# A change to a kernel

A Trainium2 kernel in raw Bass. Each change is traced through the code before it is run; then its result is given, and at the end why.

## The inputs

From the reference program:

~~~python
kernel_name = 'mk_prb_d1_jaxref_r8_42e1d9'
~~~

The reference program's inputs, by name, type and shape:

~~~text
L0_attn_hidden_states: float32 [1, 1024, 512]
L0_attn_in_proj_w: float32 [18560, 512]
L0_attn_conv_w: float32 [10240, 1, 4]
L0_attn_conv_b: float32 [10240]
L0_attn_dt_bias: float32 [128]
L0_attn_A_log: float32 [128]
L0_attn_D: float32 [128]
L0_attn_norm_w: float32 [8192]
L0_attn_out_proj_w: float32 [512, 8192]
L0_ffn_weight: float32 [512, 512]
L0_ffn_bias: float32 [512]
L0_ffn_weight_scale: float32 [512, 16, 1]
L0_ffn_weight_zp: float32 [512, 16, 1]
~~~

## The kernel

This version passes the check below. Parts that the changes do not touch are left out, as marked.

~~~python
from contextlib import ExitStack
import concourse.bass as bass
from concourse import mybir
P = 128
F32 = mybir.dt.float32
F32R = mybir.dt.float32r
ALU = mybir.AluOpType
ACT = mybir.ActivationFunctionType
SEQ, HID = 1024, 512
HEADS, HEAD_DIM = 128, 64
GROUPS, STATE = 8, 128
INNER = HEADS * HEAD_DIM
GROUP_CH = INNER // GROUPS
CONV_DIM = INNER + 2 * GROUPS * STATE
PROJ = INNER + CONV_DIM + HEADS
TAPS = 4
EPS = 1e-5
QUANT_GROUP, QUANT_MAX = 32, 15.0
KT = HID // P
HALF = 512
CH = P
NCH = SEQ // CH
CPB = HALF // CH
PAIRS = INNER // P
PPG = PAIRS // GROUPS
Z0, X0 = 0, PAIRS
B0, C0 = 2 * PAIRS, 2 * PAIRS + GROUPS
DT0 = 2 * PAIRS + 2 * GROUPS
VEC = 66
NEG_ACS, DT, WD, DEC, DCOL, NCOL = 0, 16, 32, 48, 64, 65
# ... lines 31 to 36 stand in the diff
        def sb(name, shape, dt=F32):
            return ctx.enter_context(nc.sbuf_tensor(name, shape, dt))
        def sem(name):
            return ctx.enter_context(nc.semaphore(name))
        xn_hi = sb("xn_hi", [P, KT, SEQ], F32R)
        xn_lo = sb("xn_lo", [P, KT, SEQ], F32R)
# ... lines 43 to 45 left out
        wo_raw = sb("wo_raw", [P, HID])
        wo_hi = sb("wo_hi", [P, PPG * HID], F32R)
        wo_lo = sb("wo_lo", [P, PPG * HID], F32R)
        ys = sb("ys", [P, PPG * SEQ])
        y_hi = [sb(f"y_hi{s}", [P, 4, P], F32R) for s in range(2)]
        y_lo = [sb(f"y_lo{s}", [P, 4, P], F32R) for s in range(2)]
        acc = sb("acc", [P, SEQ // P, HID])
        xT = [sb(f"xT{s}", [P, SEQ]) for s in range(2)]
# ... lines 54 to 56 left out
        g_T = sb("g_T", [P, SEQ])
        vec = [sb(f"vec{s}", [P, VEC]) for s in range(2)]
        cpar = [sb(f"cpar{s}", [P, TAPS + 1]) for s in range(2)]
        acs_row = sb("acs_row", [MR + 4, SEQ], F32R)
        zs = sb("zs", [P, SEQ])
        yoff = sb("yoff", [P, SEQ])
        ysum = sb("ysum", [P, SEQ])
        ysq = sb("ysq", [P, SEQ])
        sqs = sb("sqs", [P, SEQ])
        em = sb("em", [P, 2, SEQ])
# ... lines 67 to 70 left out
        ident = sb("ident", [P, P])
        inv_raw = sb("inv_raw", [P, INV_W])
# ... lines 73 to 78 stand in the diff
        bn_out = sb("bn_out", [P, 8, 2])
        rs = sb("rs", [P, 5, 8])
        dpar = sb("dpar", [P, 2, PAIRS])
        te, tu = (t[:, :, :].rearrange("p c n -> p (c n)") for t in (xs, xw))
        tt = ys[:, 0:PAIRS * VEC]
        xn = ys[:, 0:8 * HID].rearrange("p (i k) -> p i k", i=8)
        ffn_st = [[ys[:, 4224 + (3 * s + j) * HID:4224 + (3 * s + j + 1) * HID] for j in range(3)] for s in range(2)]
        ps = ctx.enter_context(nc.psum_tensor("ps", [P, 8, HALF], F32))
        ps_a, ps_t, ps_n, ps_y = (ps[:, 2 * i:2 * i + 2, :] for i in range(4))
# ... lines 88 to 91 left out
        fa, ft, fn, fy = flat(ps_a), flat(ps_t), flat(ps_n), flat(ps_y)
        acs_d = nc.dram_tensor("acs_parts", [2, HEADS, SEQ], F32, kind="Internal").ap()
        inv_d = nc.dram_tensor("inverse_scales", [HID // QUANT_GROUP, HID], F32, kind="Internal").ap()
# ... lines 95 to 103 left out
        const_ready, mask_step, sel_ready = sem("const_ready"), sem("mask_step"), sem("sel_ready")
        ln_step, ln_root = sem("ln_step"), sem("ln_root")
        xn_turned, xn_hi_ready, xn_lo_ready = sem("xn_turned"), sem("xn_hi_ready"), sem("xn_lo_ready")
# ... lines 107 to 109 left out
        ffn_quant, ffn_round, ffn_deq = sem("ffn_quant"), sem("ffn_round"), sem("ffn_deq")
# ... lines 111 to 115 left out
        tap_first, taps, conv_done = sem("tap_first"), sem("taps"), sem("conv_done")
        b_turned, b_kept, g_done, g_kept = sem("b_turned"), sem("b_kept"), sem("g_done"), sem("g_kept")
        x_turned, xs_ready = sem("x_turned"), sem("xs_ready")
        row_spread, e_ready, ebc_ready = sem("row_spread"), sem("e_ready"), sem("ebc_ready")
        z_ready, states_ready, s_step = sem("z_ready"), sem("states_ready"), sem("s_step")
        m_ready, ydiag, yoff_done = sem("m_ready"), sem("ydiag"), sem("yoff_done")
        yoff_scaled, res_added = sem("yoff_scaled"), sem("res_added")
        y_summed, y_gated, y_squared, sq_added = sem("y_summed"), sem("y_gated"), sem("y_squared"), sem("sq_added")
        sqs_clear = sem("sqs_clear")
        wo_hi_ready, wo_lo_ready = sem("wo_hi_ready"), sem("wo_lo_ready")
# ... lines 126 to 131 stand in the diff
        def conv_no(g, p):
            return g * (PPG + 2) + p + 3
        block = ctx.enter_context(nc.Block())
        @block.sync
        def _(sp):
            x_tiles = x.rearrange("(i p) k -> p i k", p=P)
            for i in range(0, 8, 4):
                sp.dma_start(acc[:, i:i + 4, :], x_tiles[:, i:i + 4, :]).then_inc(x_in, 16)
            def load_w(slot, row, after=None):
                if after is not None:
                    sp.wait_ge(hi_ready[slot], after)
                    sp.wait_ge(lo_ready[slot], after)
                sp.dma_start(w_raw[slot][:, :], w_in[bass.ds(row * P, P), :]).then_inc(raw_in[slot], 16)
            def load_cpar(slot, row, after=None):
                if after is not None:
                    sp.wait_ge(conv_done, after)
                sp.dma_start(cpar[slot][:, :], conv_par[bass.ds(row * P, P), :]).then_inc(cpar_in[slot], 16)
            sp.dma_start(inv_raw[:, :], q_scale.rearrange("g (a o) -> (g a) o", o=INV_W)).then_inc(scale_in, 16)
            load_w(0, DT0)
            load_w(1, X0)
            sp.dma_start(dtb[:, 0:1], dt_bias).then_inc(par_in, 16)
            sp.dma_start(dtb[:, 1:2], a_log).then_inc(par_in, 16)
            for h in range(2):
                sp.dma_start(dpar[h * 64:h * 64 + 64, 0, :], d_pairs[h:h + 1, :].to_broadcast([64, PAIRS])).then_inc(par_in, 16)
            sp.dma_start(dpar[:, 1, :], norm_w).then_inc(par_in, 16)
            load_cpar(0, 0)
            load_cpar(1, PAIRS)
            sp.dma_start(wo_raw[:, :], b_ffn.to_broadcast([P, HID])).then_inc(bias_in, 16)
            sp.wait_ge(inv_ready, 1)
            sp.dma_start(inv_d.rearrange("g (a o) -> (g a) o", o=INV_W), inv_raw[:, :]).then_inc(inv_out, 16)
            sp.wait_ge(inv_out, 16)
            def load_ffn(kt):
                if kt >= 2:
                    sp.wait_ge(ffn_lo, kt - 1)
                w, s, z = ffn_st[kt % 2]
                inv = zs[:, (kt % 2) * HID:(kt % 2 + 1) * HID]
                sp.dma_start(w, w_ffn[kt * P:(kt + 1) * P, :]).then_inc(ffn_in[kt % 2], 16)
                for j in range(P // QUANT_GROUP):
                    r = kt * (P // QUANT_GROUP) + j
                    rows = slice(j * QUANT_GROUP, (j + 1) * QUANT_GROUP)
                    sp.dma_start(s[rows, :], q_scale[r:r + 1, :].to_broadcast([QUANT_GROUP, HID])).then_inc(ffn_in[kt % 2], 16)
                    sp.dma_start(inv[rows, :], inv_d[r:r + 1, :].to_broadcast([QUANT_GROUP, HID])).then_inc(ffn_in[kt % 2], 16)
                    sp.dma_start(z[rows, :], q_zp[r:r + 1, :].to_broadcast([QUANT_GROUP, HID])).then_inc(ffn_in[kt % 2], 16)
# ... lines 175 to 180 left out
            load_cpar(0, PAIRS + GROUPS, 1)
            sp.wait_ge(dt_step, 19)
            sp.dma_start(acs_d[0], wo_hi[:, 4 * HID:6 * HID].bitcast(F32)).then_inc(scratch_out, 16)
            sp.dma_start(acs_d[1], wo_lo[:, 4 * HID:6 * HID].bitcast(F32)).then_inc(scratch_out, 16)
            sp.wait_ge(vec_kept, 6)
            sp.dma_start(vec_d.rearrange("q p v -> p q v"), tt.rearrange("p (q v) -> p q v", v=VEC)).then_inc(scratch_out, 16)
            sp.wait_ge(scratch_out, 48)
            sp.wait_ge(bias_added, 8)
            with sp.Fori(0, GROUPS) as g:
                with sp.Fori(0, PPG // 2) as pp:
                    for par in range(2):
                        q = g * PPG + pp * 2 + par
                        p = pp * 2 + par
# ... lines 194 to 205 stand in the diff
                gn = (g + 1) % GROUPS
                load_w(1, gn + C0, slot_no(g, PPG))
                load_cpar(1, gn + PAIRS, conv_no(g, PPG) - 1)
                load_w(0, gn + B0, slot_no(g, PPG))
                load_cpar(0, gn + PAIRS + GROUPS, conv_no(g, PPG))
            load_w(1, X0, slot_no(GROUPS, 0))
            load_w(0, Z0, slot_no(GROUPS, 0))
            for i in range(8):
                sp.wait_ge(tile_added, 8 * (GROUPS - 1) + i + 1)
                sp.dma_start(out.rearrange("(i p) o -> p i o", p=P)[:, i, :], acc[:, i, :]).then_inc(out_done, 16)
            sp.wait_ge(out_done, 8 * 16)
        @block.gpsimd
        def _(pool):
            eng = nc.gpsimd
# ... lines 220 to 239 stand in the diff
                pool.wait_ge(raw_in[slot], (no + 1) * 16)
                pool.wait_ge(hi_ready[slot], no + 1)
                if not first:
                    pool.wait_ge(proj[slot], no * 2)
                eng.tensor_tensor(w_lo[slot][:, :], w_raw[slot][:, :], w_hi[slot][:, :].bitcast(F32),
                                  ALU.subtract).then_inc(lo_ready[slot], 1)
            split_lo(0, 0, True)
            split_lo(1, 0, True)
            def quantise(kt):
# ... lines 249 to 284 stand in the diff
                        q = g * PPG + pp * 2 + par
# ... lines 286 to 301 stand in the diff
                        ins.then_inc(y_squared, 1)
                        pool.wait_ge(y_squared, q + 1)
                        pool.wait_ge(sqs_clear, g + 1)
                        eng.tensor_tensor(sqs[:, :], sqs[:, :], ysq[:, :], ALU.add).then_inc(sq_added, 1)
                split_lo(0, slot_no(g, PPG) + 1)
                split_lo(1, slot_no(g, PPG) + 1)
        @block.scalar
        def _(act):
            eng = nc.scalar
            def split_hi(slot, no, first=False):
# ... lines 312 to 315 left out
                eng.activation(w_hi[slot][:, :], w_raw[slot][:, :], ACT.Copy).then_inc(hi_ready[slot], 1)
            def first_tap(dst, src, h, cp):
                eng.activation(dst[:, h * HALF:(h + 1) * HALF], src[:, h * HALF:(h + 1) * HALF], ACT.Identity,
                               bias=cp[:, TAPS:TAPS + 1], scale=cp[:, TAPS - 1:TAPS]).then_inc(tap_first, 1)
            def silu(dst, no):
                act.wait_ge(taps, (no + 1) * 6)
                eng.activation(dst[:, :], dst[:, :], ACT.Silu).then_inc(conv_done, 1)
            split_hi(0, 0, True)
# ... lines 324 to 343 stand in the diff
            act.wait_ge(dt_step, 2)
            eng.activation(te, em[:, 1, :], ACT.Exp, scale=-1.0).then_inc(dt_act, 1)
            act.wait_ge(par_in, 80)
            eng.activation(exp_a[:, :], dtb[:, 1:2], ACT.Exp).then_inc(dt_act, 1)
            act.wait_ge(dt_act, 1)
            eng.activation(yoff[:, :], te, ACT.Ln, bias=1.0).then_inc(dt_act, 1)
            act.wait_ge(dt_act, 3)
            eng.activation(ysq[:, :], yoff[:, :], ACT.Exp, scale=-1.0).then_inc(dt_act, 1)
# ... lines 352 to 362 left out
            for c in range(NCH):
                eng.activation(xs[:, c, :], em[:, 1, c * CH:(c + 1) * CH], ACT.Exp, scale=-1.0,
                               bias=em[:, 1, c * CH + CH - 1:c * CH + CH]).then_inc(dt_act, 1)
            eng.activation(dec_end[:, :], em[:, 1, CH - 1::CH], ACT.Exp).then_inc(dt_act, 1)
            round_ffn(2)
# ... lines 368 to 373 left out
            round_ffn(3)
            ffn_high(2)
            ffn_high(3)
            silu(b_T, 1)
            silu(c_T, 2)
# ... lines 379 to 384 stand in the diff
                        q = g * PPG + pp * 2 + par
                        p = pp * 2 + par
# ... lines 387 to 395 stand in the diff
                                                     bias=v[:, NEG_ACS + 2 * c + h:NEG_ACS + 2 * c + h + 1])
                            ins.then_inc(e_ready, 1)
                        def tap(half):
# ... lines 399 to 435 stand in the diff
                    first_tap(c_T, fn, h, cpar[0])
                split_hi(0, slot_no(g, PPG) + 1)
# ... lines 438 to 450 stand in the diff
        @block.vector
        def _(dve):
            eng = nc.vector
            def newton(src, eps, scale, step_sem, root_sem, base, roots):
                def step(ins, k):
                    ins.then_inc(step_sem, 1)
                    dve.wait_ge(step_sem, base + k)
                step(eng.tensor_scalar(rs[:, 0, :], src, scale, eps, ALU.mult, ALU.add), 1)
                step(eng.reciprocal(rs[:, 1, :], rs[:, 0, :]), 2)
                dve.wait_ge(root_sem, roots)
                step(eng.tensor_tensor(rs[:, 3, :], rs[:, 2, :], rs[:, 2, :], ALU.mult), 3)
                step(eng.tensor_tensor(rs[:, 3, :], rs[:, 3, :], rs[:, 0, :], ALU.mult), 4)
                step(eng.tensor_scalar(rs[:, 3, :], rs[:, 3, :], -0.5, 1.5, ALU.mult, ALU.add), 5)
                step(eng.tensor_tensor(rs[:, 4, :], rs[:, 3, :], rs[:, 2, :], ALU.mult), 6)
            def taps_of(dst, src, h, cp, no):
                dve.wait_ge(tap_first, no * 2 + h + 1)
                for k in range(1, TAPS):
                    lo = h * HALF + (k if h == 0 else 0)
                    hi = (h + 1) * HALF
                    eng.scalar_tensor_tensor(out=dst[:, lo:hi], in0=src[:, lo - k:hi - k], scalar=cp[:, TAPS - 1 - k:TAPS - k],
                                             in1=dst[:, lo:hi], op0=ALU.mult, op1=ALU.add).then_inc(taps, 1)
# ... lines 472 to 475 left out
            for i in range(8):
                dve.wait_ge(x_in, 32)
                eng.bn_stats(out=bn_raw[:, i, :], in_=acc[:, i, :]).then_inc(ln_step, 1)
            for i in range(8):
                dve.wait_ge(ln_step, i + 1 if i else 8)
                eng.bn_aggr(out=bn_out[:, i, :], in_=bn_raw[:, i, :]).then_inc(ln_step, 1)
# ... lines 482 to 520 left out
            for c in range(NCH):
                cs = slice(c * CH, (c + 1) * CH)
                eng.tensor_tensor_scan(em[:, 1, cs], ones[:, :], em[:, 0, cs], 0.0, ALU.mult, ALU.add).then_inc(dt_step, 1)
# ... lines 524 to 529 left out
            step(eng.tensor_tensor(tu, te, dt, ALU.mult))
# ... lines 531 to 533 left out
            for kind, scale in ((NEG_ACS, -1.0), (DT, 1.0), (WD, 1.0), (DEC, 1.0)):
                dve.wait_ge(vec_turned, kind // 16 + 1)
                eng.tensor_scalar(t3[:, :, kind:kind + 16].rearrange("p q (c h) -> p q c h", h=2),
                                  ft.rearrange("p (c q h) -> p q c h", c=NCH, h=2), scale, None, ALU.mult).then_inc(vec_kept, 1)
# ... lines 538 to 542 left out
                taps_of(c_T, fa, h, cpar[0], 2)
            for i in range(8):
# ... lines 545 to 563 stand in the diff
                        q = g * PPG + pp * 2 + par
                        p = pp * 2 + par
# ... lines 566 to 572 stand in the diff
                            for dst, kind in ((xs, DT), (xw, WD)):
                                w = v[:, kind + half * CPB * 2:kind + (half + 1) * CPB * 2]
                                ins = eng.tensor_tensor(dst[:, cs, :].rearrange("p c (h d) -> p (c h) d", h=2),
                                                        ps_t[:, half, :].rearrange("p (n d) -> p n d", d=HEAD_DIM),
                                                        w.unsqueeze(2).to_broadcast([P, CPB * 2, HEAD_DIM]), ALU.mult)
                            ins.then_inc(xs_ready, 1)
                        def scores(h):
                            dve.wait_ge(g_kept, g * 2 + 2)
                            dve.wait_ge(e_ready, q * 4 + 2 * h + 2)
                            eng.scalar_tensor_tensor(out=em[:, h, :], in0=em[:, h, :], scalar=1.0, in1=g_T[:, :],
                                                     op0=ALU.min, op1=ALU.mult).then_inc(m_ready, 1)
# ... lines 584 to 591 stand in the diff
                            if c == CPB:
                                dve.wait_ge(states_ready, q * 2 + 2)
                            for h in range(2):
                                hs = slice(h * HEAD_DIM, (h + 1) * HEAD_DIM)
                                dve.wait_ge(s_step, q * 13 + (1 if c == 1 else 2 * (c - 1) + h))
                                eng.scalar_tensor_tensor(out=st[:, c, hs], in0=st[:, c - 1, hs],
# ... lines 598 to 635 stand in the diff
            def project(dst, slot, no, halves=(0, 1), kts=range(KT)):
                if 0 in kts:
                    pe.wait_ge(hi_ready[slot], no + 1)
                    pe.wait_ge(lo_ready[slot], no + 1)
                for h in halves:
                    for kt in kts:
                        for n, (w, a) in enumerate(((w_hi, xn_hi), (w_hi, xn_lo), (w_lo, xn_hi))):
                            ins = eng.matmul(dst[:, h, :], w[slot][:, kt * P:(kt + 1) * P], a[:, kt, h * HALF:(h + 1) * HALF],
# ... lines 644 to 655 stand in the diff
                        c = half * CPB + k
                        ins = eng.matmul(ps_t[:, half, k * P:(k + 1) * P], b_T[:, c * CH:(c + 1) * CH],
                                         c_T[:, c * CH:(c + 1) * CH], start=True, stop=True)
                    ins.then_inc(g_done, 1)
            pe.wait_ge(const_ready, 2)
            for b in range(8):
                half, kt = divmod(b, KT)
                pe.wait_ge(ln_step, 22 + 4 * half + 4)
# ... lines 664 to 671 stand in the diff
            project(ps_a, 1, 1)
            def ffn_tile(i):
# ... lines 674 to 681 left out
                for kt in range(KT):
                    ks = slice(kt * HID, (kt + 1) * HID)
                    for a, w in ((xn_hi, wo_hi), (xn_hi, wo_lo), (xn_lo, wo_hi)):
                        ins = eng.matmul(ffn_ps(i), a[:, kt, i * P:(i + 1) * P], w[:, ks], start=(n == 0), stop=(n == 3 * KT - 1))
                        n += 1
                ins.then_inc(ffn_done, 1)
            pe.wait_ge(dt_step, 19)
            for kind in range(4):
# ... lines 690 to 693 left out
                for c in range(NCH):
                    dst = ft[:, c * P:(c + 1) * P]
                    if kind < 3:
                        src = (em[:, 1, c * CH:(c + 1) * CH], sqs[:, c * CH:(c + 1) * CH], xw[:, c, :])[kind]
                        ins = eng.transpose(dst, src, ident[:, :])
                    else:
                        ins = eng.matmul(dst, dec_end[:, c:c + 1].to_broadcast([P, P]), ident[:, :], start=True, stop=True)
                ins.then_inc(vec_turned, 1)
            for i in range(8):
# ... lines 703 to 711 stand in the diff
                        q = g * PPG + pp * 2 + par
# ... lines 713 to 719 stand in the diff
                            for k in range(CPB):
# ... lines 721 to 727 stand in the diff
                                pe.wait_ge(xs_ready, q * 2 + half + 1)
                            else:
                                pe.wait_ge(e_ready, q * 4 + 2 * (kind - 1) + half + 1)
                            eng.matmul(ps_t[:, half, :], sel[:, kind, :], acs_row[:, half * HALF:(half + 1) * HALF],
                                       start=True, stop=True).then_inc(row_spread, 1)
                        def new_states(chunks):
                            for c in chunks:
                                ins = eng.matmul(fn[:, c * CH:(c + 1) * CH], b_nat[:, c, :], xw[:, c, :], start=True, stop=True)
                            ins.then_inc(states_ready, 1)
                        def scores_x(h):
                            pe.wait_ge(m_ready, q * 2 + h + 1)
                            hs = slice(h * HEAD_DIM, (h + 1) * HEAD_DIM)
                            for c in range(NCH):
                                cs = slice(c * CH, (c + 1) * CH)
                                ins = eng.matmul(fy[hs, cs], xs[:, c, hs], em[:, h, cs], start=True, stop=True)
                            ins.then_inc(ydiag, 1)
                        pe.wait_ge(row_in, (q + 1) * 32)
# ... lines 745 to 759 stand in the diff
                        pe.wait_ge(s_step, q * 13 + 13)
                        for c in range(1, NCH):
                            ins = eng.matmul(fn[:, c * CH:(c + 1) * CH], st[:, c - 1, :], c_T[:, c * CH:(c + 1) * CH],
                                             start=True, stop=True)
# ... lines 764 to 795 stand in the diff
    from concourse import mybir as _mybir
# ... lines 797 to 824 left out
~~~

## The check

Each version is built for the chip and then run in the instruction-level simulator with its race detector on. The run must end, and the outputs must be finite and agree with the reference within bounds. A version can fail by a data race, a semaphore race, a deadlock, NaN or inf, wrong values, a read of memory that it has not written, or a refusal by the build. The simulator fills memory that was never written with NaN and refuses most reads of bytes that still belong to an earlier tile.

## Change 1, to the kernel above

~~~diff
--- before.py
+++ after.py
@@ -31,6 +31,7 @@
 MR = CH // 2
 FAR = -1e30
 INV_W = HID * HID // QUANT_GROUP // P
+START = 1
 ROUND = 12582912.0
 def mamba_ffn_kernel(nc, x, w_in, conv_par, dt_bias, a_log, d_pairs, norm_w, w_out, w_ffn, b_ffn, q_scale, q_zp, out):
     with ExitStack() as ctx:
@@ -73,6 +74,8 @@
         sel = sb("sel", [MR + 4, 3, P], F32R)
         ones = sb("ones", [P, CH])
         dtb = sb("dtb", [P, 2])
+        quant_bias = sb("quant_bias", [P, 2])
+        warm = sb("warm", [P, 1])
         exp_a = sb("exp_a", [P, 1])
         dec_end = sb("dec_end", [P, NCH])
         bn_raw = sb("bn_raw", [P, 8, 6])
@@ -126,6 +129,7 @@
         sq_done, rs_step, rs_root = sem("sq_done"), sem("rs_step"), sem("rs_root")
         y_hi_ready, y_lo_ready, y_used = sem("y_hi_ready"), sem("y_lo_ready"), sem("y_used")
         tile_added = sem("tile_added")
+        TURN_AT = 4
         HH = SEQ // P * 2
         def slot_no(g, p):
             return g * (PPG + 1) + p + 2
@@ -194,12 +198,12 @@
                         load_w(1, q + X0 + 1, slot_no(g, p))
                         load_w(0, q + Z0, slot_no(g, p))
                         load_cpar((1 + par) % 2, (q + 1), conv_no(g, p) - 1)
-                        sp.wait_ge(res_added, q)
+                        sp.wait_ge(res_added, START + q)
                         sp.dma_start(vec[par][:, :], vec_d.rearrange("q p v -> (q p) v")[bass.ds(q * P, P), :]).then_inc(vec_in[par], 16)
-                        sp.wait_ge(wo_hi_ready, q)
-                        sp.wait_ge(wo_lo_ready, q)
+                        sp.wait_ge(wo_hi_ready, START + q)
+                        sp.wait_ge(wo_lo_ready, START + q)
                         sp.dma_start(wo_raw[:, :], w_out[bass.ds(q * P, P), :]).then_inc(wo_in, 16)
-                        sp.wait_ge(row_spread, q * 6)
+                        sp.wait_ge(row_spread, START + q * 6)
                         for part in range(2):
                             sp.dma_start(acs_row[MR + 2 * part:MR + 2 * part + 2, :].bitcast(F32),
                                          acs_d[part][bass.ds(q * 2, 2), :]).then_inc(row_in, 16)
@@ -220,20 +224,22 @@
             eng.memset(ident[:, :], 0.0).then_inc(mask_step, 1)
             eng.memset(mask[:, :], 1.0).then_inc(mask_step, 1)
             eng.memset(ones[:, :], 1.0).then_inc(mask_step, 1)
-            pool.wait_ge(mask_step, 3)
+            eng.memset(quant_bias[:, 0:1], -ROUND).then_inc(mask_step, 1)
+            eng.memset(quant_bias[:, 1:2], QUANT_MAX).then_inc(mask_step, 1)
+            pool.wait_ge(mask_step, 5)
             eng.affine_select(out=ident[:, :], in_=ident[:, :], compare_op=ALU.not_equal, fill=1.0, base=0,
                               pattern=[[-1, P]], channel_multiplier=1).then_inc(const_ready, 1)
             eng.affine_select(out=mask[:, :], in_=mask[:, :], compare_op=ALU.is_ge, fill=0.0, base=0,
                               pattern=[[1, CH]], channel_multiplier=-1).then_inc(const_ready, 1)
             eng.memset(b_T[0:MR, :], FAR).then_inc(mask_step, 1)
             eng.memset(c_T[0:MR, 0:P], 1.0).then_inc(mask_step, 1)
-            pool.wait_ge(mask_step, 5)
+            pool.wait_ge(mask_step, 7)
             far = b_T[0:MR, :].rearrange("p (c i) -> p c i", c=NCH)
             eng.affine_select(out=far, in_=far, compare_op=ALU.is_ge, fill=0.0, base=-1,
                               pattern=[[0, NCH], [-1, CH]], channel_multiplier=2).then_inc(const_ready, 1)
             eng.affine_select(out=c_T[0:MR, 0:P], in_=c_T[0:MR, 0:P], compare_op=ALU.is_ge, fill=0.0, base=0,
                               pattern=[[1, P]], channel_multiplier=-2).then_inc(mask_step, 1)
-            pool.wait_ge(mask_step, 6)
+            pool.wait_ge(mask_step, 8)
             eng.affine_select(out=c_T[0:MR, 0:P], in_=c_T[0:MR, 0:P], compare_op=ALU.is_ge, fill=0.0, base=1,
                               pattern=[[-1, P]], channel_multiplier=2).then_inc(const_ready, 1)
             def split_lo(slot, no, first=False):
@@ -249,36 +255,44 @@
                 w, s, z = ffn_st[kt % 2]
                 inv = zs[:, (kt % 2) * HID:(kt % 2 + 1) * HID]
                 pool.wait_ge(ffn_in[kt % 2], (kt // 2 + 1) * 13 * 16)
-                for k, ins in enumerate((lambda: eng.tensor_tensor(w, w, inv, ALU.mult), lambda: eng.tensor_tensor(w, w, z, ALU.add),
-                                         lambda: eng.tensor_scalar(w, w, 0.0, QUANT_MAX, ALU.max, ALU.min))):
-                    ins().then_inc(ffn_quant, 1)
-                    pool.wait_ge(ffn_quant, kt * 3 + k + 1)
+                eng.tensor_tensor(w, w, inv, ALU.mult).then_inc(ffn_quant, 1)
+                pool.wait_ge(ffn_quant, kt * 2 + 1)
+                eng.tensor_tensor(w, w, z, ALU.add).then_inc(ffn_quant, 1)
             def dequantise(kt):
                 w, s, z = ffn_st[kt % 2]
-                ks = slice(kt * HID, (kt + 1) * HID)
-                pool.wait_ge(ffn_round, kt * 2 + 2)
+                pool.wait_ge(ffn_round, kt * 4 + 4)
                 eng.tensor_tensor(w, w, z, ALU.subtract).then_inc(ffn_deq, 1)
                 pool.wait_ge(ffn_deq, kt * 2 + 1)
                 eng.tensor_tensor(w, w, s, ALU.mult).then_inc(ffn_deq, 1)
+            def ffn_low(kt):
+                w = ffn_st[kt % 2][0]
+                ks = slice(kt * HID, (kt + 1) * HID)
                 pool.wait_ge(ffn_hi, kt + 1)
                 pool.wait_ge(ffn_deq, kt * 2 + 2)
                 eng.tensor_tensor(wo_lo[:, ks], w, wo_hi[:, ks].bitcast(F32), ALU.subtract).then_inc(ffn_lo, 1)
             quantise(0)
             quantise(1)
             dequantise(0)
+            ffn_low(0)
+            split_lo(0, 1)
             dequantise(1)
-            split_lo(0, 1)
+            ffn_low(1)
             quantise(2)
             split_lo(1, 1)
             quantise(3)
             dequantise(2)
+            ffn_low(2)
             dequantise(3)
+            ffn_low(3)
             pool.wait_ge(ln_step, 30)
             pool.wait_ge(bias_in, 16)
             for i in range(8):
                 eng.tensor_tensor(acc[:, i, :], acc[:, i, :], wo_raw[:, :], ALU.add).then_inc(bias_added, 1)
             split_lo(1, 2)
             split_lo(0, 2)
+            nc.gpsimd.sem_inc(y_summed, START)
+            nc.gpsimd.sem_inc(y_gated, START)
+            nc.gpsimd.sem_inc(sq_added, START)
             with pool.Fori(0, GROUPS) as g:
                 with pool.Fori(0, PPG // 2) as pp:
                     for par in range(2):
@@ -286,16 +300,16 @@
                         p = pp * 2 + par
                         split_lo(1, slot_no(g, p) + 1)
                         split_lo(0, slot_no(g, p) + 1)
-                        pool.wait_ge(y_hi_ready, g * HH)
-                        pool.wait_ge(y_lo_ready, g * HH)
+                        pool.wait_ge(y_hi_ready, START + g * HH)
+                        pool.wait_ge(y_lo_ready, START + g * HH)
                         y = ys[:, bass.ds(p * SEQ, SEQ)]
-                        pool.wait_ge(res_added, q + 2)
+                        pool.wait_ge(res_added, START + q + 2)
                         eng.tensor_tensor(ysum[:, CH:], ysum[:, CH:], yoff[:, CH:], ALU.add).then_inc(y_summed, 1)
-                        pool.wait_ge(y_summed, q + 1)
-                        pool.wait_ge(z_ready, q * 2 + 2)
+                        pool.wait_ge(y_summed, START + q + 1)
+                        pool.wait_ge(z_ready, START + q * 2 + 2)
                         eng.tensor_tensor(y, ysum[:, :], zs[:, :], ALU.mult).then_inc(y_gated, 1)
-                        pool.wait_ge(y_gated, q + 1)
-                        pool.wait_ge(sq_added, q)
+                        pool.wait_ge(y_gated, START + q + 1)
+                        pool.wait_ge(sq_added, START + q)
                         for half in (1, 0):
                             yh = ys[:, bass.ds(p * SEQ + half * HALF, HALF)]
                             ins = eng.tensor_tensor(ysq[:, half * HALF:(half + 1) * HALF], yh, yh, ALU.mult)
@@ -324,20 +338,25 @@
             split_hi(1, 0, True)
             def round_ffn(kt):
                 w = ffn_st[kt % 2][0]
-                act.wait_ge(ffn_quant, kt * 3 + 3)
+                act.wait_ge(ffn_quant, kt * 2 + 2)
                 eng.activation(w, w, ACT.Copy, bias=ROUND).then_inc(ffn_round, 1)
-                act.wait_ge(ffn_round, kt * 2 + 1)
-                eng.activation(w, w, ACT.Copy, bias=-ROUND).then_inc(ffn_round, 1)
+                act.wait_ge(ffn_round, kt * 4 + 1)
+                eng.activation(w, w, ACT.Relu, bias=quant_bias[:, 0:1]).then_inc(ffn_round, 1)
+                act.wait_ge(ffn_round, kt * 4 + 2)
+                eng.activation(w, w, ACT.Relu, bias=quant_bias[:, 1:2], scale=-1.0).then_inc(ffn_round, 1)
+                act.wait_ge(ffn_round, kt * 4 + 3)
+                eng.activation(w, w, ACT.Copy, bias=QUANT_MAX, scale=-1.0).then_inc(ffn_round, 1)
             def ffn_high(kt):
                 act.wait_ge(ffn_deq, kt * 2 + 2)
                 eng.activation(wo_hi[:, kt * HID:(kt + 1) * HID], ffn_st[kt % 2][0], ACT.Copy).then_inc(ffn_hi, 1)
+            act.wait_ge(mask_step, 5)
             act.wait_ge(ln_step, 18)
             eng.activation(rs[:, 2, :], rs[:, 1, :], ACT.Sqrt).then_inc(ln_root, 1)
-            round_ffn(0)
             for b in range(8):
                 half, kt = divmod(b, KT)
                 act.wait_ge(xn_turned, b + 1)
                 eng.activation(xn_hi[:, kt, half * HALF:(half + 1) * HALF], ps[:, b, :], ACT.Copy).then_inc(xn_hi_ready, 1)
+            round_ffn(0)
             round_ffn(1)
             ffn_high(0)
             split_hi(0, 1)
@@ -379,6 +398,10 @@
             split_hi(1, 2)
             split_hi(0, 2)
             act.wait_ge(ffn_done, 8)
+            nc.scalar.sem_inc(ebc_ready, START)
+            nc.scalar.sem_inc(z_ready, START)
+            nc.scalar.sem_inc(y_hi_ready, START)
+            nc.scalar.sem_inc(wo_hi_ready, START)
             with act.Fori(0, GROUPS) as g:
                 with act.Fori(0, PPG // 2) as pp:
                     for par in range(2):
@@ -387,9 +410,9 @@
                         v = vec[par]
                         cp, x_next = cpar[(1 + par) % 2], xT[(par + 1) % 2]
                         act.wait_ge(vec_in[par], (g * (PPG // 2) + pp + 1) * 16)
-                        act.wait_ge(ydiag, q * 2)
+                        act.wait_ge(ydiag, START + q * 2)
                         def decays(h, half):
-                            act.wait_ge(row_spread, q * 6 + 2 * h + half + 1)
+                            act.wait_ge(row_spread, START + q * 6 + 2 * h + half + 1)
                             for k in range(CPB):
                                 c = half * CPB + k
                                 ins = eng.activation(em[:, h, c * CH:(c + 1) * CH], ft[:, c * CH:(c + 1) * CH], ACT.Exp,
@@ -399,37 +422,47 @@
                             act.wait_ge(proj[1], slot_no(g, p) * 2 + half + 1)
                             if half == 0:
                                 act.wait_ge(cpar_in[(1 + par) % 2], (g * 5 + pp + (3 + par) // 2 + 1) * 16)
-                                act.wait_ge(res_added, q + 1)
+                                act.wait_ge(res_added, START + q + 1)
                             first_tap(x_next, fa, half, cp)
                         tap(0)
                         decays(0, 0)
                         decays(0, 1)
+                        decays(1, 0)
                         tap(1)
-                        decays(1, 0)
                         decays(1, 1)
-                        act.wait_ge(y_summed, q)
+                        act.wait_ge(y_summed, START + q)
                         for half in range(2):
-                            act.wait_ge(row_spread, q * 6 + 5 + half)
+                            act.wait_ge(row_spread, START + q * 6 + 5 + half)
                             eng.activation(yoff[:, half * HALF:(half + 1) * HALF], ft[:, half * HALF:(half + 1) * HALF],
                                            ACT.Exp).then_inc(ebc_ready, 1)
                         split_hi(1, slot_no(g, p) + 1)
-                        act.wait_ge(y_used, g * HH)
+                        act.wait_ge(y_used, START + g * HH)
                         act.wait_ge(wo_in, (q + 1) * 16)
                         eng.activation(wo_hi[:, bass.ds(p * HID, HID)], wo_raw[:, :], ACT.Identity,
                                        scale=v[:, NCOL:NCOL + 1]).then_inc(wo_hi_ready, 1)
                         silu(x_next, conv_no(g, p))
-                        act.wait_ge(y_gated, q)
+                        act.wait_ge(y_gated, START + q)
                         for half in range(2):
                             act.wait_ge(proj[0], slot_no(g, p) * 2 + half + 1)
                             eng.activation(zs[:, half * HALF:(half + 1) * HALF], fa[:, half * HALF:(half + 1) * HALF],
                                            ACT.Silu).then_inc(z_ready, 1)
                         split_hi(0, slot_no(g, p) + 1)
+                        eng.activation(warm[:, :], ones[:, 0:1], ACT.Exp)
+                def y_high(j):
+                    i, half = divmod(j, 2)
+                    act.wait_ge(y_gated, START + g * PPG + PPG)
+                    act.wait_ge(y_used, START + g * HH + max(j - 1, 0))
+                    act.wait_ge(y_lo_ready, START + g * HH + max(j - 1, 0))
+                    src = ys[:, half * 4 * SEQ:(half + 1) * 4 * SEQ].rearrange("p (c t) -> p c t", c=4)[:, :, i * P:(i + 1) * P]
+                    eng.activation(y_hi[half][:, :, :], src, ACT.Copy).then_inc(y_hi_ready, 1)
                 act.wait_ge(g_done, g * 2 + 2)
                 act.wait_ge(cpar_in[1], (g * 5 + 6) * 16)
                 for h in range(2):
                     act.wait_ge(proj[0], slot_no(g, PPG) * 2 + h + 1)
                     first_tap(b_T, fa, h, cpar[1])
-                act.wait_ge(yoff_done, g * PPG + PPG)
+                y_high(0)
+                y_high(1)
+                act.wait_ge(yoff_done, START + g * PPG + PPG)
                 act.wait_ge(cpar_in[0], (g * 5 + 7) * 16)
                 for h in range(2):
                     act.wait_ge(proj[1], slot_no(g, PPG) * 2 + h + 1)
@@ -438,13 +471,8 @@
                 split_hi(1, slot_no(g, PPG) + 1)
                 silu(b_T, conv_no(g, PPG))
                 silu(c_T, conv_no(g, PPG) + 1)
-                act.wait_ge(y_gated, g * PPG + PPG)
-                for j in range(HH):
-                    i, half = divmod(j, 2)
-                    act.wait_ge(y_used, g * HH + max(j - 1, 0))
-                    act.wait_ge(y_lo_ready, g * HH + max(j - 1, 0))
-                    src = ys[:, half * 4 * SEQ:(half + 1) * 4 * SEQ].rearrange("p (c t) -> p c t", c=4)[:, :, i * P:(i + 1) * P]
-                    eng.activation(y_hi[half][:, :, :], src, ACT.Copy).then_inc(y_hi_ready, 1)
+                for j in range(2, HH):
+                    y_high(j)
                     if j == 3:
                         act.wait_ge(rs_step, g * 6 + 2)
                         eng.activation(rs[:, 2, :], rs[:, 1, :], ACT.Sqrt).then_inc(rs_root, 1)
@@ -545,19 +573,25 @@
                 dve.wait_ge(ffn_done, i + 1)
                 dve.wait_ge(bias_added, i + 1)
                 eng.tensor_tensor(acc[:, i, :], ffn_ps(i), acc[:, i, :], ALU.add).then_inc(ffn_added, 1)
-            def keep_bg(n):
+            def keep_b(n):
                 for half in range(2):
                     dve.wait_ge(b_turned, n * 2 + half + 1)
                     eng.tensor_copy(b_nat[:, half * CPB:(half + 1) * CPB, :],
                                     ps_t[:, half, :].rearrange("p (c n) -> p c n", c=CPB)).then_inc(b_kept, 1)
+            def keep_g(n):
                 for half in range(2):
                     dve.wait_ge(g_done, n * 2 + half + 1)
                     eng.tensor_tensor(g_T[:, half * HALF:(half + 1) * HALF].rearrange("p (c n) -> p c n", c=CPB),
                                       ps_t[:, half, :].rearrange("p (c n) -> p c n", c=CPB),
                                       mask[:, :].unsqueeze(1).to_broadcast([P, CPB, CH]), ALU.mult).then_inc(g_kept, 1)
-            keep_bg(0)
+            keep_b(0)
+            keep_g(0)
             eng.memset(sqs[:, :], 0.0).then_inc(sqs_clear, 1)
             eng.memset(bn_raw[:, 0, :], 0.0).then_inc(res_added, 1)
+            nc.vector.sem_inc(yoff_scaled, START)
+            nc.vector.sem_inc(y_lo_ready, START)
+            nc.vector.sem_inc(wo_lo_ready, START)
+            nc.vector.sem_inc(res_added, START)
             with dve.Fori(0, GROUPS) as g:
                 with dve.Fori(0, PPG // 2) as pp:
                     for par in range(2):
@@ -566,7 +600,7 @@
                         v = vec[par]
                         cp, x_next, x_now = cpar[(1 + par) % 2], xT[(par + 1) % 2], xT[par]
                         dve.wait_ge(vec_in[par], (g * (PPG // 2) + pp + 1) * 16)
-                        dve.wait_ge(ydiag, q * 2)
+                        dve.wait_ge(ydiag, START + q * 2)
                         for half in range(2):
                             dve.wait_ge(x_turned, q * 2 + half + 1)
                             cs = slice(half * CPB, (half + 1) * CPB)
@@ -584,8 +618,7 @@
                         taps_of(x_next, fa, 0, cp, conv_no(g, p))
                         scores(0)
                         taps_of(x_next, fa, 1, cp, conv_no(g, p))
-                        scores(1)
-                        dve.wait_ge(yoff_done, q)
+                        dve.wait_ge(yoff_done, START + q)
                         dve.wait_ge(states_ready, q * 2 + 1)
                         eng.tensor_copy(st[:, 0, :], fn[:, 0:CH]).then_inc(s_step, 1)
                         for c in range(1, NCH - 1):
@@ -598,38 +631,47 @@
                                                          scalar=v[:, DEC + 2 * c + h:DEC + 2 * c + h + 1],
                                                          in1=fn[:, c * CH + h * HEAD_DIM:c * CH + (h + 1) * HEAD_DIM],
                                                          op0=ALU.mult, op1=ALU.add).then_inc(s_step, 1)
-                        dve.wait_ge(wo_hi_ready, q + 1)
+                        scores(1)
+                        dve.wait_ge(wo_hi_ready, START + q + 1)
                         ws = bass.ds(p * HID, HID)
                         eng.scalar_tensor_tensor(out=wo_lo[:, ws], in0=wo_raw[:, :], scalar=v[:, NCOL:NCOL + 1],
                                                  in1=wo_hi[:, ws].bitcast(F32), op0=ALU.mult, op1=ALU.subtract).then_inc(wo_lo_ready, 1)
-                        dve.wait_ge(yoff_done, q + 1)
-                        dve.wait_ge(ebc_ready, q * 2 + 2)
+                        dve.wait_ge(yoff_done, START + q + 1)
+                        dve.wait_ge(ebc_ready, START + q * 2 + 2)
                         eng.tensor_tensor(yoff[:, CH:], fn[:, CH:], yoff[:, CH:], ALU.mult).then_inc(yoff_scaled, 1)
-                        dve.wait_ge(ydiag, q * 2 + 2)
-                        dve.wait_ge(y_gated, q)
+                        dve.wait_ge(ydiag, START + q * 2 + 2)
+                        dve.wait_ge(y_gated, START + q)
                         eng.scalar_tensor_tensor(out=ysum[:, :], in0=x_now[:, :], scalar=v[:, DCOL:DCOL + 1], in1=fy,
                                                  op0=ALU.mult, op1=ALU.add).then_inc(res_added, 1)
                 for h in range(2):
                     taps_of(b_T, fa, h, cpar[1], conv_no(g, PPG))
+                def y_low(j):
+                    i, half = divmod(j, 2)
+                    dve.wait_ge(y_gated, START + g * PPG + PPG)
+                    dve.wait_ge(y_hi_ready, START + g * HH + j + 1)
+                    dve.wait_ge(y_used, START + g * HH + max(j - 1, 0))
+                    src = ys[:, half * 4 * SEQ:(half + 1) * 4 * SEQ].rearrange("p (c t) -> p c t", c=4)[:, :, i * P:(i + 1) * P]
+                    eng.tensor_tensor(y_lo[half][:, :, :], src, y_hi[half][:, :, :].bitcast(F32), ALU.subtract).then_inc(y_lo_ready, 1)
+                y_low(0)
+                y_low(1)
                 for h in range(2):
                     taps_of(c_T, fn, h, cpar[0], conv_no(g, PPG) + 1)
-                dve.wait_ge(y_gated, g * PPG + PPG)
-                for j in range(HH):
+                for j in range(2, HH):
                     i, half = divmod(j, 2)
-                    dve.wait_ge(y_hi_ready, g * HH + j + 1)
-                    dve.wait_ge(y_used, g * HH + max(j - 1, 0))
-                    src = ys[:, half * 4 * SEQ:(half + 1) * 4 * SEQ].rearrange("p (c t) -> p c t", c=4)[:, :, i * P:(i + 1) * P]
-                    eng.tensor_tensor(y_lo[half][:, :, :], src, y_hi[half][:, :, :].bitcast(F32), ALU.subtract).then_inc(y_lo_ready, 1)
+                    y_low(j)
                     if j == 3:
                         dve.wait_ge(sq_done, g + 1)
                         newton(ps_y[:, 0, 0:8], EPS, 1.0 / GROUP_CH, rs_step, rs_root, g * 6, g + 1)
                         eng.memset(sqs[:, :], 0.0).then_inc(sqs_clear, 1)
                     if j >= 3 and half == 1:
                         for t in ([6, 7] if j == HH - 1 else [i - 1]):
-                            dve.wait_ge(y_used, g * HH + 2 * t + 2)
+                            dve.wait_ge(y_used, START + g * HH + 2 * t + 2)
                             eng.scalar_tensor_tensor(out=acc[:, t, :], in0=ps_a[:, t % 2, :], scalar=rs[:, 4, t:t + 1],
                                                      in1=acc[:, t, :], op0=ALU.mult, op1=ALU.add).then_inc(tile_added, 1)
-                keep_bg(g + 1)
+                    if j == 2 * TURN_AT + 1:
+                        keep_b(g + 1)
+                    if j == 2 * TURN_AT + 3:
+                        keep_g(g + 1)
         @block.tensor
         def _(pe):
             eng = nc.tensor
@@ -644,12 +686,13 @@
                                              start=(kt == 0 and n == 0), stop=(kt == KT - 1 and n == 2))
                     if KT - 1 in kts:
                         ins.then_inc(proj[slot], 1)
-            def turn_bg(n):
+            def turn_b(n):
                 for half in range(2):
                     for k in range(CPB):
                         c = half * CPB + k
                         ins = eng.transpose(ps_t[:, half, k * P:(k + 1) * P], b_T[:, c * CH:(c + 1) * CH], ident[:, :])
                     ins.then_inc(b_turned, 1)
+            def scores_bc(n):
                 for half in range(2):
                     pe.wait_ge(b_kept, n * 2 + half + 1)
                     for k in range(CPB):
@@ -664,8 +707,10 @@
                 for k in range(4):
                     ins = eng.transpose(ps[:, b, k * P:(k + 1) * P], xn[:, half * 4 + k, kt * P:(kt + 1) * P], ident[:, :])
                 ins.then_inc(xn_turned, 1)
+            pe.wait_ge(xn_lo_ready, 4)
+            project(ps_a, 0, 0, (0,))
             pe.wait_ge(xn_lo_ready, 8)
-            project(ps_a, 0, 0)
+            project(ps_a, 0, 0, (1,))
             project(ps_n, 1, 0)
             project(ps_y, 0, 1)
             pe.wait_ge(dt_step, 1)
@@ -703,9 +748,14 @@
                 ffn_tile(i)
             pe.wait_ge(vec_kept, 4)
             pe.wait_ge(conv_done, 3)
-            turn_bg(0)
+            turn_b(0)
+            scores_bc(0)
             pe.wait_ge(ffn_added, 8)
             pe.wait_ge(sel_ready, 8)
+            nc.tensor.sem_inc(ydiag, START)
+            nc.tensor.sem_inc(yoff_done, START)
+            nc.tensor.sem_inc(y_used, START)
+            nc.tensor.sem_inc(row_spread, START)
             with pe.Fori(0, GROUPS) as g:
                 with pe.Fori(0, PPG // 2) as pp:
                     for par in range(2):
@@ -713,7 +763,7 @@
                         p = pp * 2 + par
                         x_now = xT[par]
                         pe.wait_ge(conv_done, conv_no(g, p))
-                        pe.wait_ge(ebc_ready, q * 2)
+                        pe.wait_ge(ebc_ready, START + q * 2)
                         pe.wait_ge(b_kept, g * 2 + 2)
                         pe.wait_ge(g_kept, g * 2 + 2)
                         for half in range(2):
@@ -721,7 +771,7 @@
                                 c = half * CPB + k
                                 ins = eng.transpose(ps_t[:, half, k * P:(k + 1) * P], x_now[:, c * CH:(c + 1) * CH], ident[:, :])
                             ins.then_inc(x_turned, 1)
-                        pe.wait_ge(z_ready, q * 2)
+                        pe.wait_ge(z_ready, START + q * 2)
                         project(ps_a, 1, slot_no(g, p), (0,))
                         def spread(kind, half):
                             if kind == 0:
@@ -745,15 +795,16 @@
                         spread(0, 0)
                         project(ps_a, 1, slot_no(g, p), (1,), (0,))
                         spread(0, 1)
-                        project(ps_a, 1, slot_no(g, p), (1,), (1, 2, 3))
+                        project(ps_a, 1, slot_no(g, p), (1,), (1, 2))
                         spread(1, 0)
-                        pe.wait_ge(yoff_scaled, q)
+                        project(ps_a, 1, slot_no(g, p), (1,), (3,))
+                        pe.wait_ge(yoff_scaled, START + q)
                         new_states(range(CPB))
                         spread(1, 1)
                         new_states(range(CPB, NCH - 1))
+                        pe.wait_ge(res_added, START + q + 1)
+                        scores_x(0)
                         spread(2, 0)
-                        pe.wait_ge(res_added, q + 1)
-                        scores_x(0)
                         spread(2, 1)
                         pe.wait_ge(taps, conv_no(g, p) * 6 + 6)
                         project(ps_a, 0, slot_no(g, p), (0,))
@@ -764,32 +815,36 @@
                         ins.then_inc(yoff_done, 1)
                         project(ps_a, 0, slot_no(g, p), (1,))
                         scores_x(1)
-                pe.wait_ge(z_ready, (g * PPG + PPG) * 2)
+                pe.wait_ge(z_ready, START + (g * PPG + PPG) * 2)
                 project(ps_a, 0, slot_no(g, PPG))
-                pe.wait_ge(yoff_scaled, g * PPG + PPG)
+                pe.wait_ge(yoff_scaled, START + g * PPG + PPG)
                 project(ps_n, 1, slot_no(g, PPG))
                 pe.wait_ge(taps, conv_no(g, PPG) * 6 + 6)
-                pe.wait_ge(wo_lo_ready, g * PPG + PPG)
+                pe.wait_ge(wo_lo_ready, START + g * PPG + PPG)
                 for i in range(8):
                     if i == 1:
-                        pe.wait_ge(sq_added, g * PPG + PPG)
-                        pe.wait_ge(res_added, g * PPG + PPG + 1)
+                        pe.wait_ge(sq_added, START + g * PPG + PPG)
+                        pe.wait_ge(res_added, START + g * PPG + PPG + 1)
                         for t in range(8):
                             ins = eng.matmul(ps_y[:, 0, t:t + 1], sqs[:, t * P:(t + 1) * P], ones[:, 0:1], start=True, stop=True)
                         ins.then_inc(sq_done, 1)
                     if i >= 2:
                         pe.wait_ge(tile_added, g * 8 + i - 1)
+                    if i == TURN_AT:
+                        pe.wait_ge(conv_done, conv_no(g, PPG) + 2)
+                        pe.wait_ge(ebc_ready, START + (g * PPG + PPG) * 2)
+                        turn_b(g + 1)
+                    if i == TURN_AT + 1:
+                        scores_bc(g + 1)
                     n = 0
                     for half in range(2):
-                        pe.wait_ge(y_lo_ready, g * HH + 2 * i + half + 1)
+                        pe.wait_ge(y_lo_ready, START + g * HH + 2 * i + half + 1)
                         for k in range(4):
                             ws = slice((half * 4 + k) * HID, (half * 4 + k + 1) * HID)
                             for a, w in ((y_hi, wo_hi), (y_hi, wo_lo), (y_lo, wo_hi)):
                                 ins = eng.matmul(ps_a[:, i % 2, :], a[half][:, k, :], w[:, ws], start=(n == 0), stop=(n == 23))
                                 n += 1
                         ins.then_inc(y_used, 1)
-                pe.wait_ge(conv_done, conv_no(g, PPG) + 2)
-                turn_bg(g + 1)
 def kernel(**inputs):
     import numpy as _np
     import concourse.bacc as _bacc
~~~

### Trace

1. Hunks in order.
   - Constants `START`, `TURN_AT`; SBUF `quant_bias` (8 B), `warm` (4 B).
   - SP: START added to waits on `res_added`, `wo_hi_ready`, `wo_lo_ready`, `row_spread`.
   - Pool: two memsets, `mask_step` targets 5/7/8; quantise loses its clip; `ffn_low` split off and `split_lo(0, 1)` moved; START increments and waits.
   - ACT: four-step `round_ffn`; round 0 after the `xn_hi` loop; START; `decays(1,0)` before `tap(1)`; `warm`; `y_high(0)`, `y_high(1)` earlier.
   - DVE: `keep_b`/`keep_g` split, used at j=9 and j=11; START; `scores(1)` after the state chain; `y_low(0)`, `y_low(1)` earlier.
   - PE: `turn_b`/`scores_bc` at i=4/i=5; half projection after `xn_lo_ready` 4; `spread` and `scores_x(0)` reordered; START.

2. Space. Counting the printed buffers and likely sizes for the omitted ones: xn 32768, w 12288, wo_raw 2048, wo 32768, ys 32768, y_hi/y_lo 8192, acc 16384, xT 8192, b_T/c_T 8192, xs/xw/b_nat/st up to 16384, g_T 4096, vec/cpar 568, acs_row 4096, five rows 20480, em 8192, small ones about 4300. That gives about 211716 against about 212,800. The omitted shapes are estimates, but the growth is 12 bytes, or 64 if each is padded to 32. It fits by this estimate.

3. `mask_step`. Five memsets give 5 and Pool waits 5 before issuing any further increment, so ACT's `act.wait_ge(mask_step, 5)` needs all five, `ones` and `quant_bias` included. Two more memsets give 7 and the affine_select gives 8. Both Relu biases are written before their first read, and `warm` reads the written `ones`.

4. Rounding arithmetic. w+ROUND rounds; Relu(w-ROUND)=max(r,0); Relu(15-that); then 15 minus it = min(max(r,0),15). Clipping at integer bounds commutes with rounding. A test value 17.3 gives 17, 17, 0, 15; -2 gives 0, 15, 0. Correct. ACT waits kt*4+1, +2, +3 between the in-place steps, and Pool waits `kt * 4 + 4`.

5. `ffn_quant`: two increments per kt. For kt=1 Pool waits 3, ACT 4; for kt=3 Pool waits 7, ACT 8. Consistent.

6. Does moving `split_lo(0, 1)` ahead of `ffn_low(1)` hang? It needs `raw_in[0]`, `hi_ready[0]` 2, `proj[0]` 2. ACT runs round 0, round 1, `ffn_high(0)`, `split_hi(0, 1)`; those need quantise(0), quantise(1) and dequantise(0), all earlier on Pool. ACT's order is the same there, with `ffn_high(1)` after `split_hi(0, 1)`, so the passing version already had slot 0's second split finish before `ffn_low(1)`. SP's load order (lines 175-180 are omitted) therefore could not depend on `ffn_low(1)` for that load. `proj[0]` gets one increment per half from the two calls, total 2. No cycle.

7. The early half projection reads `xn_*[:, kt, 0:512]`, blocks b=0..3, and writes bank 0. The value 4 covers those blocks if `xn_lo` runs in b order (that loop is omitted, but the `xn_hi` loop is in b order). Bank 0 held block 0 only, whose reads precede that. Banks 4..7 still being read are untouched.

8. START bookkeeping. Each of ydiag, yoff_done, y_used, row_spread (PE), ebc_ready, z_ready, y_hi_ready, wo_hi_ready (ACT), yoff_scaled, y_lo_ready, wo_lo_ready, res_added (DVE), y_summed, y_gated, sq_added (Pool) gets one `sem_inc` on its only incrementing engine, before the loop. Printed waits all carry START. `res_added` is 2 at loop entry: PE and ACT wait 2 at q=0, Pool waits 3 after trip 0, and q=63 Pool waits 66, its final value.

9. Can a trailing sequencer increment be mistaken for completion? For `res_added` the memset of `bn_raw` also increments. SP's q=0 wait of 1 can be met by either, since a sequencer increment need not follow the datapath's completion. Both come from DVE in program order, and that wait guards only the first load of `vec[0]`, which has no earlier reader. From q=1 the wait of 2 needs both, and the next DVE increment comes much later, after waits on other engines that themselves need `res_added` 2. No data hazard results; a detector that separates sequencer from datapath might object, which remains a small risk. For the other semaphores the `sem_inc` runs before later instructions are dispatched.

10. Loop order, q=0. PE: spread(0,0), project kt0, spread(0,1), kt1-2, spread(1,0) needing `e_ready` 1, kt3, then states. ACT: tap(0), decays(0,0), (0,1), (1,0) needing `row_spread` START+3, then tap(1) needing `proj[1]` after kt3. `decays(1,0)` needs only spread(1,0), which precedes kt3. spread(2,0) needs `e_ready` 3, spread(2,1) needs 4. `scores_x(0)` needs `m_ready` 1: DVE `scores(0)` follows half-0 taps, which need only tap(0). No cycle.

11. Moved `scores(1)`. The state chain needs `states_ready` 1 and 2, neither dependent on `m_ready` 2. PE's `s_step` 13 is met before `scores_x(1)` waits on `m_ready` 2, and DVE waits on `ydiag` START+2 later still. ACT's rewrite of `em` waits on `ydiag` START+q*2. Ordered.

12. Early y_high/y_low. j=0 and j=1 wait on `y_used` and `y_lo_ready` at START+g*16, so the previous group's readers are done. `y_gated` START+g*8+8 comes from Pool, which needs z and `res_added` of the last pair, among counts that none of the early y_high or y_low raises. `b_T` taps precede y_low(0) on DVE, and PE's `taps` wait before reusing ps_a is for b only; c's projection is in ps_n. Slots alternate: j=2 waits one use and one y_lo.

13. Tail turn, middle trip. At i=4 PE has tile_added g*8+3 (t=2, at j=7), both silus through conv_done +2, and ebc_ready for the last ps_t readers. turn_b writes banks 2-3. DVE at j=9: y_low(9) needs y_used START+8 (i=3 done), adds t=3, then keep_b. PE i=5 needs tile_added 4, issued before keep_b, then b_kept, then scores_bc. DVE at j=11 needs y_used 10 from i=4, then keep_g waits g_done, issued before i=5's matmuls. No circle.

14. Overwrites: `b_nat` follows b_turned, after PE's last new_states (matmuls complete in order). `g_T` is read only by DVE scores, whose `m_ready` PE awaits before it raises the `ydiag` count that DVE waits for. Next `x_turned` into ps_t waits g_kept. `b_T` rewrite waits `g_done` g*2+2; `c_T` waits yoff_done. g=7 produces group index 8, as the old trailing calls did.

15. `warm` is rewritten each trip on ACT with nobody reading it, and between two writes ACT waits for a `row_spread` count that PE raises only after waiting for `e_ready` from ACT's later compute.

16. Weighing: no deciding fault is found. The riskiest new access is `turn_b(g+1)` writing ps_t inside the output loop, closed by `pe.wait_ge(ebc_ready, START + (g * PPG + PPG) * 2)` and the conv_done wait. The residual doubt is the doubly incremented `res_added`. The forecast is that the version will pass.

Verdict before the run: it passes the check (chance of passing: 80 in 100).

### Result

The version failed with a semaphore race.

~~~text
SemaphoreRace: SP (I-2962) waits for semaphore $163 res_added >= 1, which can be met by DVE (I-1373) (incremented it to 1) and also by DVE (I-1377) (incremented it to 2): on hardware the wait may pass after either.
~~~

## Trying a fix

Step 9 names this: SP (I-2962) waits for `res_added` >= 1, DVE I-1373 is the `bn_raw` memset's increment, and I-1377 the added `sem_inc`, ordered after neither the wait nor I-1373. A DVE wait between them supplies that order; other START semaphores have no earlier printed increment.

~~~diff
--- before.py
+++ after.py
@@ -592,4 +592,5 @@
             nc.vector.sem_inc(y_lo_ready, START)
             nc.vector.sem_inc(wo_lo_ready, START)
+            dve.wait_ge(res_added, 1)
             nc.vector.sem_inc(res_added, START)
             with dve.Fori(0, GROUPS) as g:
~~~

The new wait holds the `sem_inc` until the memset has raised `res_added` to 1, so the step to 2 follows the increment that SP counts. Totals stay the same: PE and ACT still get 2, Pool 3 after trip 0. The memset depends on nothing later, so no cycle arises. What remains is a fault hidden behind this one, perhaps in the reordered tail or a left-out line. Chance of passing: 85 in 100.

The patched version failed with a data race.

~~~text
PsumBankConflict: PSUM bank conflict (core 0): PE WRITE(ps) and the earlier DVE READ(ps) both use PSUM bank 0, partitions 0-31, and nothing orders them: the earlier instruction is DVE instruction #374 and engine PE is only synchronized with DVE instructions through #373. Two engines may not access one 2048-byte PSUM bank within the same 32-partition quadrant at the same time, reads included and whether or not their bytes overlap (here partitions 0-127 on DVE and 0-127 on PE): the bank is one single-ported RAM per partition and the hardware does not arbitrate. On trn2 the NEFF runs to completion and NRT reports TRAINIUM_NC_ERROR_TYPE_PSUM_COLLISION (NRT_EXEC_COMPLETED_WITH_ERR, code 1004), a colliding read can return corrupted data and a colliding Activation or DVE write is mostly dropped; measured for every pairing of a PE write, an Activation read or write and a DVE read or write in one block, clean across quadrants and across banks. Order the two with a semaphore wait, or put them on different banks. (neuron-cc's scheduler fences such pairs, in a pass concourse does not run; Tile s
~~~

### A second try, on top of the first

The first fault is gone and another that it hid shows. PE WRITE(ps) meets an earlier DVE READ(ps), DVE #374, in bank 0; PE knows DVE only through #373. The message's end is cut. Likely #373 is `y_low(15)`, which PE awaits through `y_lo_ready`, and #374 the next DVE instruction, the tile add t=6 reading `ps_a[:, 0, :]`. PE's last tail wait is `tile_added` g*8+6, covering t=0 to 5. The next group's `project(ps_a, 1, ...)` overwrites bank 0, then bank 1, which t=7 reads. Formerly `keep_bg(g + 1)` followed both adds, so `b_kept` and `g_kept` ordered them. Moving `keep_b` to j=9 and `keep_g` to j=11 removed that. PE needs `tile_added` g*8+8 after its output loop; a wait inside the pair loop would repeat needlessly.

~~~diff
--- before.py
+++ after.py
@@ -847,4 +847,5 @@
                                 n += 1
                         ins.then_inc(y_used, 1)
+                pe.wait_ge(tile_added, g * 8 + 8)
 def kernel(**inputs):
     import numpy as _np
~~~

Eight adds per group make g*8+8 exact, covering the bank 0 and bank 1 reads of t=6 and t=7. Those adds need `y_used` START+g*16+16 at most, which PE has raised before the new wait, so no cycle forms. Other ps_t, ps_n and ps_y reuses are held by `g_kept`, `ebc_ready`, `conv_done` and the earlier tile waits. The remaining risk is a third fault, not yet reached by the run. Chance of passing: 87 in 100.

The patched version passed the check.

The pass bears out both causes and cures both faults, though the patched version was not run on a chip. The second wait adds more order than bank 0 needs: the next group's x transposes into `ps_t` now also wait for tile adds t=6 and t=7. Bank 1 was already held: half 1 follows `spread(0, 0)`, whose `xs_ready` wait needs a DVE instruction issued after t=7. Group 7 needs no such wait, since no projection follows it. The g*8+6 that the second try names is PE's last tail wait on `tile_added` only; the waits on `y_lo_ready` for i=7 come after it.

## Why change 1 failed

The rule behind the first failure is that an increment which a wait did not count is safe when ordered after the wait or after the increments it counted. The bare increment is sequencer work, and the Trainium skill says the sequencer waits only for earlier instructions to be dispatched, so it can land before the memset's. Before the change SP's target was 0 at q=0. Its target 1 at q=1 lay below an increment at the end of a DVE trip, itself held behind PE's wait on the memset's count.

On a chip this pair does no harm: the first wait guards nothing that the old always-true wait guarded, and every later printed wait needs a count of at least 2.

The second failure does threaten data. The Trainium skill says two engines may not access one PSUM bank in one quadrant together, and that colliding reads mostly return wrong data.

The trace in hindsight. Step 9 found the exact pair ("SP's q=0 wait of 1 can be met by either") and then dismissed it because no data was at risk. The check names a semaphore race as a failure by itself, so the forecast should have counted it as deciding.

Steps 13 and 14 followed the early `keep_b` and `keep_g` only through the `ps_t`, `b_nat` and `g_T` hazards. They did not ask which `ps_a` reads the old `b_kept` and `g_kept` counts had covered as well. Step 13 stops at t=3 and the keeps at j=9 and j=11, while t=6 and t=7 are added at j=15. The second run showed the hazard on bank 0 that this left, once the first fault no longer hid it.

To carry over. When semaphores gain a starting offset, compare each wait's target with the increments that can reach it: one that the wait does not count, that can meet the wait in place of one it counts, and that is ordered after neither the wait nor the increments it counts, fails this check even if no data depends on it. When a copy-out that other engines wait on moves earlier, list which later reads its semaphore used to cover.
